# A change to a kernel

A Trainium2 kernel in Tile. Each change is traced through the code before it is run; then its result is given, and at the end why.

## The inputs

From the reference program:

~~~python
kernel_name = 'mk_gnn_ffn_d1_gnn_r8_071fa7'
~~~

The reference program's inputs, by name, type and shape:

~~~text
x: float32 [6250, 256]
src: int32 [100000]
dst: int32 [100000]
edge_attr_96: float32 [100000, 96]
L0_gnn_u: float32 [8, 64]
L0_gnn_W1: float32 [608, 1024]
L0_gnn_b1: float32 [1024]
L0_gnn_W2: float32 [1024, 256]
L0_gnn_b2: float32 [256]
L0_ffn_gate_w: float32 [256, 16]
L0_ffn_gate_b: float32 [16]
L0_ffn_w1: float32 [16, 256, 512]
L0_ffn_b1: float32 [16, 512]
L0_ffn_w2: float32 [16, 512, 256]
L0_ffn_b2: float32 [16, 256]
L0_ffn_gamma: float32 [256]
L0_ffn_beta: float32 [256]
~~~

## The kernel

This version passes the check below. Parts that the changes do not touch are left out, as marked.

~~~python
from contextlib import ExitStack
import concourse.bass as bass
import concourse.tile as tile
from concourse import mybir
from concourse.bass import IndirectOffsetOnAxis, ds
from concourse.masks import make_identity
from concourse._compat import with_exitstack
F32 = mybir.dt.float32
BF16 = mybir.dt.bfloat16
I32 = mybir.dt.int32
U32 = mybir.dt.uint32
AF = mybir.ActivationFunctionType
OP = mybir.AluOpType
# ... lines 14 to 16 left out
P = 125
PA = 80
RR = 8
GW = 2
WE = 20
WB = 5
JR = (6, 5, 5, 10, 21, 20, 28)
GR = (1, 1, 1, 2, 3, 2, 1)
# ... lines 25 to 27 left out
GS = 4
SB = 256
NA = 14
# ... lines 31 to 35 left out
XB = 5
# ... lines 37 to 42 left out
def kernel_body(
# ... lines 44 to 49 left out
    w1: bass.AP,
# ... lines 51 to 60 left out
):
    nc = tc.nc
    N, D = x.shape
    E, EF = edge.shape
    GF = u.shape[1]
    HID = w1.shape[1]
    NE = gate_w.shape[1]
    NT = N // P
# ... lines 69 to 71 left out
    HC = HID // 128
    FF = 512
    FC = FF // 128
    KC = (D + 3 * EF) // 128
    KR = D + 3 * EF - 128 * KC
# ... lines 77 to 79 left out
    NR = (2 * N - NE) // SB + NE
    NB = NA + NR
    DR = D + 7
    NG = (NT + GS - 1) // GS
    ER = EP * sum(JR)
    REG = [(ER - EP * sum(JR[:c + 1]), j) for c, j in enumerate(JR)]
    N0 = NT - GS * (NG - 1)
    GRP = [(GS * (NG - 1 - g), GS * (NG - 1 - g) + (GS if g else N0)) for g in range(NG)]
    assert N == NT * P and E == EJ * P and ER % (E // 100) == 0 and GW + sum(GR) == NG and sum(IB) == NG
    assert NA * SB <= N and NA + 3 <= NS <= NB and NR <= P
    assert KR == 32 and HC % 4 == 0 and GS * P <= 512 and NT <= GS * NE and wpack.shape[1] == WROW and D == DC * 128 and GF <= 128 and EF <= 128
    assert WE % (2 * WB) == 0 and WB * EF <= 512 and N0 == 2 and GW == 2 and P * GRP[GW - 1][0] <= EP * JR[0] <= ER // 2 and all(i == 1 for i in IB[:GW])
    dram = ctx.enter_context(tc.tile_pool(name="dram", bufs=1, space=DRAM))
    rows_d = dram.tile([ER, 2 * EF], F32, name="rows_d")
    carry_d = dram.tile([len(JR) * EP, 2 * EF], F32, name="carry_d")
    xg_d = dram.tile([NE * N, DR], F32, name="xg_d")
    y_d = dram.tile([NE * N, D], I32, name="y_d")
    def halves(o, i):
        return [(o[a:z], i[a:z]) for a, z in ((0, PA), (PA, P))]
    const = ctx.enter_context(tc.tile_pool(name="const", bufs=1))
    row_i = const.tile([128, 128], F32, name="row_i")
    nc.gpsimd.iota(row_i, pattern=[[1, 128]], base=0, channel_multiplier=0,
                   allow_small_or_imprecise_dtypes=True)
    part_i = const.tile([128, 1], F32, name="part_i")
    nc.gpsimd.iota(part_i, pattern=[[0, 1]], base=0, channel_multiplier=1,
# ... lines 105 to 109 left out
    node_i = const.tile([P, NT], F32, name="node_i")
    nc.gpsimd.iota(node_i, pattern=[[P, NT]], base=0, channel_multiplier=1,
                   allow_small_or_imprecise_dtypes=True)
    erow = const.tile([P, NE], F32, name="erow")
    nc.gpsimd.iota(erow, pattern=[[N, NE]], base=0, channel_multiplier=0, allow_small_or_imprecise_dtypes=True)
    before = const.tile([128, 128], F32, name="before")
    eps_t = const.tile([128, 1], F32, name="eps_t")
    nc.vector.memset(eps_t, EPS)
    meta = ctx.enter_context(tc.tile_pool(name="meta", bufs=1))
    ne_n = meta.tile([P, NT], F32, name="ne_n")
    rc_n = meta.tile([P, NT], F32, name="rc_n")
    cross = meta.tile([P, NT], F32, name="cross")
    gate_m = meta.tile([P, NT], F32, name="gate_m")
    first_i = meta.tile([P, NT], I32, name="first_i")
    next_i = meta.tile([P, NT], I32, name="next_i")
    cnt_f = meta.tile([P, NT], F32, name="cnt_f")
    gap = meta.tile([1, 1], F32, name="gap")
    M = meta.tile([P, NT + 1, NE], F32, name="M")
    wgt = ctx.enter_context(tc.tile_pool(name="wgt", bufs=1))
    w1x = wgt.tile([128, KC, HID], F32, name="w1x")
# ... lines 130 to 133 left out
    u0 = wgt.tile([GF, 1], F32, name="u0")
# ... lines 135 to 137 left out
    fill = wgt.tile([128, DR], F32, name="fill")
    star_f = wgt.tile([P, 1], F32, name="star_f")
    star_i = wgt.tile([1, 1], I32, name="star_i")
    slot_e = wgt.tile([P, NE], F32, name="slot_e")
    edges = ExitStack()
    di_p = edges.enter_context(tc.tile_pool(name="di_p", bufs=1, side="right"))
    keep = [di_p.tile([P, RR, j], F32, name="keep%d" % c) for c, j in enumerate(JR)]
    bar = [di_p.tile([P, RR, j], F32, name="bar%d" % c) for c, j in enumerate(JR)]
    kall = di_p.tile([P, len(JR), RR], F32, name="kall")
    chunks = []
    for c, j in enumerate(JR):
        k = -(-j // JS)
        cut = [j * i // k for i in range(k + 1)]
        chunks += [(c, cut[i], cut[i + 1] - cut[i]) for i in reversed(range(k))]
# ... lines 152 to 160 left out
    ix = edges.enter_context(tc.tile_pool(name="ix", bufs=1, side="right"))
    chp = edges.enter_context(tc.tile_pool(name="ch", bufs=1, side="right"))
    win1 = ExitStack()
    w1p = win1.enter_context(tc.tile_pool(name="win1", bufs=2, side="right"))
    banks = ctx.enter_context(ExitStack())
    eps = banks.enter_context(tc.tile_pool(name="eps", bufs=1, space=PSUM))
    mlp = ExitStack()
    ld = mlp.enter_context(tc.tile_pool(name="ld", bufs=2))
    ga = mlp.enter_context(tc.tile_pool(name="ga", bufs=4))
    wk = mlp.enter_context(tc.tile_pool(name="wk", bufs=2))
    htp = mlp.enter_context(tc.tile_pool(name="ht", bufs=HC + 1))
    gtp = mlp.enter_context(tc.tile_pool(name="gt", bufs=2))
    sm = mlp.enter_context(tc.tile_pool(name="sm", bufs=2))
    xall = ld.tile([P, XB, GS, DR], F32, name="xt", bufs=1)
    win0 = ExitStack()
    w0p = win0.enter_context(tc.tile_pool(name="win0", bufs=2))
    EP_ = {}
    def open_raw():
        win0.close()
        EP_["raw"] = edges.enter_context(tc.tile_pool(name="raw", bufs=JB))
    def open_rows():
        win1.close()
        EP_["rw"] = edges.enter_context(tc.tile_pool(name="rw", bufs=JB, side="right"))
    pTp = banks.enter_context(tc.tile_pool(name="pT", bufs=1, space=PSUM))
    accp = banks.enter_context(tc.tile_pool(name="acc", bufs=5, space=PSUM))
    pGp = banks.enter_context(tc.tile_pool(name="pG", bufs=1, space=PSUM))
# ... lines 187 to 189 left out
    misfit = ix.tile([1, 1], I32, name="misfit")
    shift = ix.tile([1, 1], I32, name="shift")
    early = w1p.tile([P, 2 * WE * EF], F32, name="w1")
    L100 = E // 100
    ids100 = early[:100, 0:L100 + WE].bitcast(I32)
    viol = early[:100, L100 + WE:3 * L100 + WE].rearrange("p (h k) -> p h k", h=2)
    limit = ix.tile([100, 1], F32, name="limit")
    low = ix.tile([100, 1], F32, name="low")
    dis = [ix.tile([P, RR * J + 1], I32, name="di%d" % c) for c, (e0, J) in enumerate(REG)]
    def load_all_ids():
        L = L100
        nc.vector.memset(ids100[:, L:], N)
        src = bass.AP(tensor=dst.tensor, offset=dst.offset, ap=[[L, 100], [1, L + WE]])
# ... lines 203 to 212 left out
    def mark_runs(c):
        J = JR[c]
# ... lines 215 to 220 left out
    def limits():
        nc.vector.tensor_scalar(low, part_i[:100], float(ER // L100), float(P * GRP[GW - 1][0]), op0=OP.is_equal, op1=OP.mult)
        nc.vector.memset(limit, 2.0 * N)
        at_p = ix.tile([100, 1], F32, name="at_p")
        for c in range(len(JR) - 1):
            lo, q = P * GRP[GW + sum(GR[:c + 1]) - 1][0], REG[c][0] // L100 - 1
            assert REG[c][0] % L100 == 0
            nc.vector.tensor_scalar(at_p, part_i[:100], float(q), float(lo - 2 * N), op0=OP.is_equal, op1=OP.mult)
            nc.vector.tensor_add(limit, limit, at_p)
    def check_order():
        L = L100
        nc.vector.tensor_tensor(viol[:, 0, :], ids100[:, 0:L], ids100[:, 1:L + 1], op=OP.is_gt)
        nc.vector.tensor_tensor(viol[:, 1, :], ids100[:, 0:L], ids100[:, WE:L + WE], op=OP.is_equal)
        nc.vector.scalar_tensor_tensor(viol[:, 1, :], ids100[:, 0:L], float(P * GRP[GW - 1][0]), viol[:, 1, :],
                                       op0=OP.is_ge, op1=OP.mult)
    def check_fit():
# ... lines 237 to 246 left out
        nc.vector.tensor_scalar(shift, bad[0:1, :], 1.0, float(EP * JR[0]), op0=OP.min, op1=OP.mult)
# ... lines 248 to 250 left out
    def rows_of(c):
        n, r0 = EP * JR[c], EP * sum(JR[:c])
        if c:
            return rows_d[r0:r0 + n, :]
        if not away:
            away.append(nc.sync.value_load(shift[0:1, 0:1], min_val=0, max_val=n))
        return rows_d[ds(away[0], n), :]
    away = []
    def steps():
        for i, (c, s, n) in enumerate(chunks):
# ... lines 261 to 267 left out
            for j in reversed(range(n)):
                x_j, su, mx = raw[:, :, j, :], rw[:, :, j, 0:EF], rw[:, :, j, EF:]
                if prev is None:
                    nc.scalar.copy(su, x_j)
                    nc.scalar.copy(mx, x_j)
                    prev = x_j, x_j
                else:
                    nc.vector.tensor_tensor(su, prev[0], keep[c][:, :, s + j, None].to_broadcast(bcast), op=OP.mult)
                    nc.vector.tensor_tensor(mx, prev[1], bar[c][:, :, s + j, None].to_broadcast(bcast), op=OP.min)
# ... lines 277 to 285 left out
            to = rows_of(c).rearrange("(p r j) f -> p r j f", p=P, j=J)
            for o, i_ in halves(to[:, :, s:s + n], rw[:, :, :n]):
# ... lines 288 to 292 left out
    def for_pe(fn):
        deferred.append((clock[0], fn))
# ... lines 295 to 298 left out
    def edge_stream():
# ... lines 300 to 306 left out
        for cost, whole, end in steps():
# ... lines 308 to 310 left out
            if end is not None:
# ... lines 312 to 324 left out
    def chain_runs(c):
# ... lines 326 to 328 left out
        def over_runs():
# ... lines 330 to 335 left out
            for h in range(2):
                nc.scalar.copy(ct[:, RR - 1, h * EF:(h + 1) * EF], run[h])
            for r in reversed(range(RR - 1)):
                to = ct[:, r, 0:EF], ct[:, r, EF:]
                nc.vector.scalar_tensor_tensor(to[0], run[0], kall[:, c, r:r + 1], prev[0][:, r, :], op0=OP.mult, op1=OP.add)
                nc.vector.scalar_tensor_tensor(to[1], run[1], kb[:, r:r + 1], prev[1][:, r, :], op0=OP.min, op1=OP.max)
                run = to
# ... lines 343 to 345 left out
        def to_features():
            over_runs.pk = pk = eps.tile([EF, 3, P], F32, name="ps")
            nc.tensor.transpose(pk[:, 0, :], kp[:, 0:1].to_broadcast([P, EF]), ident[:P, :P])
            for h in range(2):
                nc.tensor.transpose(pk[:, 1 + h, :], ct[:, 0, h * EF:(h + 1) * EF], ident[:P, :P])
        def over_partitions():
            pk = over_runs.pk
            st = chp.tile([EF, 2, P + 1], F32, name="st", bufs=2)
            for h in range(2):
                if chain[0] is None:
# ... lines 356 to 372 left out
        def to_runs():
            tmp = chp.tile([P, RR, EF], F32, name="tmp")
            for h, k, o0, o1 in ((0, kp, OP.mult, OP.add), (1, kb2, OP.min, OP.max)):
                cs = ct[:, :, h * EF:(h + 1) * EF]
                nc.vector.tensor_tensor(tmp, over_runs.pc[:, None, h * EF:(h + 1) * EF].to_broadcast([P, RR, EF]),
                                        k[:, :, None].to_broadcast([P, RR, EF]), op=o0)
# ... lines 379 to 385 left out
    dsx = early[:100, 3 * L100 + WE:3 * L100 + WE + QB * 100].rearrange("p (q k) -> p q k", k=100)
    b1r = ix.tile([P, NBK], F32, name="b1r")
    def block_starts():
        nc.vector.tensor_copy(dsf, ids100[:, 0:E // 100].rearrange("p (q k) -> p q k", k=KB)[:, :, 0])
        nc.vector.tensor_tensor(dsx, ident[:100, None, :100].to_broadcast([100, QB, 100]),
                                dsf[:, :, None].to_broadcast([100, QB, 100]), op=OP.mult)
        ps_b = eps.tile([P, NBK], F32, name="ps")
        nc.tensor.matmul(ps_b, ones[:100, :P], dsx.rearrange("p q k -> p (q k)"), start=True, stop=True)
        nc.scalar.copy(b1r, ps_b)
    nhalf = ix.tile([P, NT], F32, name="nhalf")
    acc1 = ix.tile([P, NT], F32, name="acc1")
    acc2 = ix.tile([P, NT], F32, name="acc2")
    blk_f = ix.tile([P, NT], F32, name="blk_f")
    blk_i = ix.tile([P, NT], I32, name="blk_i")
    rp = ix.tile([P, NT + 1], F32, name="rp")
    sh = ix.tile([P, P], F32, name="sh")
    wrap = ix.tile([P, P], F32, name="wrap")
    def more_constants():
        nc.vector.tensor_scalar(nhalf, node_i, -0.5, None, op0=OP.add)
        nc.vector.memset(rp[:, NT:], float(E))
        nc.vector.tensor_scalar(sh, row_i[:P, :P], 1.0, part_i[:P], op0=OP.add, op1=OP.is_equal)
        nc.vector.tensor_scalar(wrap, row_i[:P, :P], float(P - 1), None, op0=OP.is_equal)
        nc.vector.tensor_scalar(wrap, wrap, ident[:P, 0:1], None, op0=OP.mult)
        nc.vector.tensor_scalar(before, row_i, part_i, None, op0=OP.is_gt)
        nc.vector.memset(cnt_f, 0.0)
        nc.vector.memset(M[:, 0, :], 0.0)
    dst_b = dst.rearrange("(b k) -> b k", k=KB)
    def node_cols(b):
        g0 = sum(IB[:b])
        return GRP[g0 + IB[b] - 1][0], GRP[g0][1]
# ... lines 416 to 426 stand in the diff
                                         in_offset=IndirectOffsetOnAxis(ap=blk_i[:, t:t + 1], axis=0))
    gbs_ = {}
    def find_edge(t):
        junk = ix.tile([P, NBK], BF16, name="junk")
        nc.scalar.activation(junk[:, :KB], gbs_.pop(t), AF.Sign, scale=-1.0, bias=nhalf[:, t:t + 1],
                             accum_out=acc2[:, t:t + 1])
    ends = {}
    def bounds(b):
        a, z = node_cols(b)
        n = z - a
        cols = slice(a, z)
        nc.vector.tensor_scalar(rp[:, cols], acc2[:, cols], float(KB), 0.5, op0=OP.add, op1=OP.mult)
        nc.vector.scalar_tensor_tensor(rp[:, cols], blk_f[:, cols], float(KB), rp[:, cols], op0=OP.mult, op1=OP.add)
    def bounds_2(b):
        a, z = node_cols(b)
        n = z - a
        cols = slice(a, z)
        ends[b] = ps_e = pGp.tile([P, GS * NE], F32, name="pg")
        nc.tensor.matmul(ps_e[:, :n], sh, rp[:, cols], start=True, stop=False)
        nc.tensor.matmul(ps_e[:, :n], wrap, rp[:, a + 1:z + 1], start=False, stop=True)
    def counts(b):
# ... lines 448 to 451 left out
        nc.vector.scalar_tensor_tensor(cnt, cnt, nf, cnt_f[:, cols], op0=OP.mult, op1=OP.add)
# ... lines 453 to 455 left out
        if b < GW:
            nc.vector.tensor_scalar(nw[:, a - W0:z - W0], ne_n[:, cols], nf, None, op0=OP.mult)
    W0 = GRP[GW - 1][0]
    nw = ix.tile([P, NT - W0], F32, name="nw")
    win_i = ix.tile([P, NT - W0], I32, name="win_i")
    flat = edge.rearrange("e f -> (e f)")[:, None]
    base = []
    def index_windows(g):
        a, z = GRP[g]
        n = z - a
        def tmp(name):
            return ix.tile([P, GS * max(IB)], F32, name=name)[:, 0:n]
        end, at_f, thr = tmp("end"), tmp("f"), tmp("m")
        nc.vector.tensor_copy(end, ends[g][:, :n])
        ends[g] = end
        nc.vector.tensor_scalar(at_f, end, float(-WE), 0.0, op0=OP.add, op1=OP.max)
        nc.vector.tensor_scalar(win_i[:, a - W0:z - W0], at_f, float(EF), None, op0=OP.mult)
        nc.vector.tensor_sub(thr, rp[:, a:z], at_f)
        G[g]["mk"] = mk = ix.tile([P, GS, 2, WE], F32, name="mk", bufs=2)
        nc.vector.tensor_tensor(mk[:, :n, 0], row_i[:P, None, 0:WE].to_broadcast([P, n, WE]),
                                thr[:, :, None].to_broadcast([P, n, WE]), op=OP.is_ge)
        nc.vector.tensor_scalar(mk[:, :n, 1], mk[:, :n, 0], 2.0, -1.0, op0=OP.mult, op1=OP.add)
        nc.vector.tensor_scalar(mk[:, :n, 1], mk[:, :n, 1], BIG, None, op0=OP.mult)
        G[g]["at"] = ld.tile([P, GS, 128 * (KC - DC + 1)], F32, name="at")
    def take_window(g, i, w):
        j = GRP[g][0] - W0 + i
        nc.gpsimd.indirect_dma_start(out=w.rearrange("p k f -> p (k f)"), out_offset=None, in_=flat,
                                     in_offset=IndirectOffsetOnAxis(ap=win_i[:, j:j + 1], axis=0))
        G[g].setdefault("win", []).append(w)
    def cut_window(g, i, k0, k1, to):
        to = cuts[0] if to is None else to
# ... lines 487 to 492 stand in the diff
        n = WE
        while n > 1:
            h = n // 2
            o = out if n == 2 else w[:, 0:h, :]
            if n % 2:
                nc.vector.tensor_tensor(w[:, 0, :], w[:, 0, :], w[:, n - 1, :], op=op)
            nc.vector.tensor_tensor(o, w[:, 0:h, :] if n > 2 else w[:, 0, :], w[:, h:2 * h, :] if n > 2 else w[:, 1, :], op=op)
            n = h
    def sum_window(g, i, cut, half):
        if half == 0:
            G[g].setdefault("pw", []).append(acc(P)[:, 0:WB * EF])
        n = WE // WB // 2
# ... lines 505 to 507 left out
    def sum_half(g, i, half):
        sum_window(g, i, cuts[0], half)
    def add_window(g, i):
        nc.vector.tensor_reduce(G[g]["at"][:, i, 0:EF], G[g]["pw"][i].rearrange("p (k f) -> p f k", f=EF), AX.X, OP.add)
    def max_window(g, i):
        w = G[g]["win"][i]
        nc.vector.tensor_tensor(w, w, G[g]["mk"][:, i, 1, :, None].to_broadcast([P, WE, EF]), op=OP.min)
        over_window(w, G[g]["at"][:, i, EF:2 * EF], OP.max)
    def mask_window(g, i):
        gi = G[g]["at"][:, i, 0:2 * EF]
        j = GRP[g][0] - W0 + i
        nc.vector.scalar_tensor_tensor(gi, gi, nw[:, j:j + 1], base[0][:, j, :], op0=OP.mult, op1=OP.add)
    def mean(at, rc):
        n = EF - KR
        nc.scalar.activation(at[:, 2 * EF:2 * EF + n], at[:, 0:n], AF.Copy, scale=rc)
        nc.scalar.activation(at[:, 2 * EF + n:].rearrange("p (q f) -> p q f", q=4),
                             at[:, None, n:EF].to_broadcast([P, 4, KR]), AF.Copy, scale=rc)
# ... lines 525 to 527 left out
    def index_nodes(b):
# ... lines 529 to 537 left out
        f, e0, J, q0, m = tmp("f"), tmp("e0"), tmp("J"), tmp("q0"), tmp("m")
        nc.vector.tensor_scalar(f, rp[:, cols], float(E - 1), None, op0=OP.min)
        nc.vector.memset(e0, float(REG[0][0]))
        nc.vector.memset(J, float(JR[0]))
        nc.vector.memset(q0, 0.0)
        for k in range(1, c + 1):
            nc.vector.tensor_scalar(m, f, float(REG[k - 1][0]), None, op0=OP.is_lt)
            for t, d in ((e0, REG[k][0] - REG[k - 1][0]), (J, JR[k] - JR[k - 1]), (q0, EP)):
                nc.vector.scalar_tensor_tensor(t, m, float(d), t, op0=OP.mult, op1=OP.add)
        q, q_i, rj = tmp("q"), tmp("q_i", I32), tmp("rj")
# ... lines 548 to 559 left out
        nc.vector.tensor_scalar(m, q, float(EP), -2.0 * EP, op0=OP.is_equal, op1=OP.mult)
        nc.vector.tensor_add(q, q, m)
        nc.vector.tensor_add(q, q, q0)
        nc.vector.tensor_scalar(next_i[:, cols], q, nf, 0.0, op0=OP.mult, op1=OP.max)
        nc.vector.scalar_tensor_tensor(m, e0, -2.0, f, op0=OP.mult, op1=OP.add)
        nc.vector.scalar_tensor_tensor(m, J, float(-EP), m, op0=OP.mult, op1=OP.add)
        nc.vector.tensor_scalar(m, m, float(ER), None, op0=OP.add)
        nc.vector.tensor_sub(m, m, node_i[:, cols])
        nc.vector.scalar_tensor_tensor(first_i[:, cols], m, nf, node_i[:, cols], op0=OP.mult, op1=OP.add)
    G = [{} for _ in GRP]
    def take_x(g):
        a, z = GRP[g]
        xt = xall[:, g % XB]
        nc.sync.dma_start(xt[:, :z - a, 0:D], x[a * P:z * P].rearrange("(i p) d -> p i d", p=P))
        G[g]["xt"] = xt
    def stats_x(g, half):
        a, z = GRP[g]
        n, xt = z - a, G[g]["xt"]
        if half == 0:
            G[g]["mv"] = sm.tile([P, GS, 2], F32, name="mva")
        for i in range(n)[half * 2:half * 2 + 2]:
            bs = sm.tile([P, 6], F32, name="bsa")
            nc.vector.bn_stats(bs, xt[:, i, 0:D])
            nc.vector.bn_aggr(G[g]["mv"][:, i, :], bs)
    def root_x(g):
        n = GRP[g][1] - GRP[g][0]
        G[g]["rs"] = rs = sm.tile([P, GS], F32, name="rsa")
        nc.scalar.activation(rs[:, :n], G[g]["mv"][:, :n, 1], AF.Sqrt, bias=eps_t[:P])
# ... lines 588 to 594 left out
    def norm_x(g):
        n = GRP[g][1] - GRP[g][0]
        G[g]["xn"] = xn = wk.tile([P, GS, D], F32, name="xn", bufs=1)
        for i in range(n):
            nc.scalar.activation(xn[:, i, :], G[g]["xt"][:, i, 0:D], AF.Identity, scale=G[g]["rs"][:, i:i + 1],
# ... lines 600 to 606 left out
    def add_b2(g):
        n = GRP[g][1] - GRP[g][0]
        xt = G[g]["xt"]
        nc.vector.tensor_tensor(xt[:, :n, 0:D], xt[:, :n, 0:D], b2b[:, None, :].to_broadcast([P, n, D]), op=OP.add)
    def take_edges(c, g, i):
        t = GRP[g][0] + i
        if i == 0:
            G[g]["at"] = ld.tile([P, GS, 128 * (KC - DC + 1)], F32, name="at")
        nc.gpsimd.indirect_dma_start(out=G[g]["at"][:, i, 0:2 * EF], out_offset=None,
                                     in_=rows_d[0:EP * sum(JR[:c + 1]), :],
# ... lines 617 to 631 left out
        nc.scalar.activation(gi, gi, AF.Copy, scale=ne_n[:, t:t + 1])
        mean(G[g]["at"][:, i, :], rc_n[:, t:t + 1])
    def turn(g, k):
        n = GRP[g][1] - GRP[g][0]
        if "inT" not in G[g]:
            G[g]["inT"] = wk.tile([128, KC + 1, GS * P], F32, name="inT")
        pT = pTp.tile([128, GS * P], F32, name="pT")
        for i in range(n):
            if k < DC:
                src = G[g]["xn"][:, i, k * 128:(k + 1) * 128]
# ... lines 642 to 644 left out
        nc.scalar.copy(G[g]["inT"][:, k, :n * P], pT[:, :n * P])
    def hidden(g, m):
        n = GRP[g][1] - GRP[g][0]
        inT = G[g]["inT"]
        def part(m, ks):
            for k in ks:
                nc.tensor.matmul(G[g]["pH"][m % 4][:, :n * P], w1x[:, k, m * 128:(m + 1) * 128], inT[:, k, :n * P],
# ... lines 652 to 660 left out
        for i in range(2):
            part(m // 4 * 4 + 2 * q + i, range(DC, KC))
        if q == 0:
            return
        for q in range(4):
            rows_q = slice(q * KR, (q + 1) * KR)
            nc.tensor.matmul(G[g]["pH"][q][:, :n * P], w1r[rows_q, m // 4, :], inT[rows_q, KC, :n * P],
# ... lines 668 to 686 left out
    def root_b(g):
        n = GRP[g][1] - GRP[g][0]
        nc.scalar.activation(G[g]["xt"][:, :n, D + 5], G[g]["mvb"][:, :n, 1], AF.Sqrt, bias=eps_t[:P])
    def scale_b(g):
# ... lines 691 to 695 left out
        nc.scalar.copy(xt[:, :n, D + 4], node_i[:, a:z])
    def turn_b(g, k):
        n = GRP[g][1] - GRP[g][0]
        if k == 0:
            G[g]["gT"] = gtp.tile([128, DC, GS * P], F32, name="gT", bufs=1)
# ... lines 701 to 703 left out
        nc.scalar.copy(G[g]["gT"][:, k, :n * P], pT[:, :n * P])
# ... lines 705 to 711 left out
    def choose(g):
# ... lines 713 to 715 left out
        nc.vector.tensor_tensor(lg[:, :n], G[g]["pL"][:, :n * NE].rearrange("p (i e) -> p i e", e=NE),
                                G[g]["xt"][:, :n, D + 5:D + 6].to_broadcast([P, n, NE]), op=OP.mult)
        nc.vector.tensor_tensor(lg[:, :n], lg[:, :n], gbs[:, None, :].to_broadcast([P, n, NE]), op=OP.add)
# ... lines 719 to 724 left out
    def rank(g):
        a, z = GRP[g]
        n, m0 = z - a, NT - z
# ... lines 728 to 730 left out
        nc.vector.tensor_tensor(mk[:, :n], i2[:, :n, :, None].to_broadcast([P, n, 2, NE]),
                                slot_e[:, None, None, :].to_broadcast([P, n, 2, NE]), op=OP.is_equal)
# ... lines 733 to 737 left out
    def rank_2(g):
        a, z = GRP[g]
        n, m0, mm = z - a, NT - z, G[g]["mm"]
# ... lines 741 to 744 left out
    def place(g):
# ... lines 746 to 748 left out
        nc.vector.tensor_tensor(rk[:, :n], G[g]["pR"][:, :n * NE].rearrange("p (i e) -> p i e", e=NE),
                                erow[:, None, :].to_broadcast([P, n, NE]), op=OP.add)
        nc.vector.tensor_tensor(mk[:, :n], mk[:, :n], rk[:, :n, None, :].to_broadcast([P, n, 2, NE]), op=OP.mult)
        posf = gtp.tile([P, GS, 2], F32, name="posf")
        nc.vector.tensor_reduce(posf[:, :n], mk[:, :n], AX.X, OP.add)
        G[g]["pos"] = pos = gtp.tile([P, GS, 2], I32, name="pos_i", bufs=3)
        nc.vector.tensor_copy(pos[:, :n], posf[:, :n])
        w0, w1 = xt[:, :n, D], xt[:, :n, D + 1]
        nc.vector.tensor_scalar(w1, dv[:, :n], 1.0, None, op0=OP.add)
        nc.vector.reciprocal(w0, w1)
        nc.vector.tensor_mul(w1, w0, dv[:, :n])
        nc.vector.tensor_copy(xt[:, :n, D + 2], posf[:, :n, 1])
        nc.vector.tensor_add(xt[:, :n, D + 3], posf[:, :n, 0], posf[:, :n, 1])
    def send(g, i):
        for k in range(2):
            d = nc.gpsimd.indirect_dma_start(out=xg_d[:, :],
# ... lines 765 to 768 left out
            nc.gpsimd.memset(gap, 0.0)
# ... lines 770 to 784 left out
    def open_experts():
        edges_until(len(JR) - 1)
        assert next(stream, None) is None
        edges.close()
        MB["pools"] = pools = ExitStack()
        for nm, bufs in (("tb", 1), ("wa", 1), ("xg", 10), ("bk", 2), ("yb", 4)):
            MB[nm] = pools.enter_context(tc.tile_pool(name=nm, bufs=bufs, side="right"))
        tb = MB["tb"]
        MB["half"] = half = tb.tile([128, 2], F32, name="half_i")
        nc.gpsimd.iota(half, pattern=[[-2 * N, 2]], base=0, channel_multiplier=-4 * N, allow_small_or_imprecise_dtypes=True)
        MB["tab_a"] = tb.tile([1, NA], I32, name="tab_a")
        MB["tab"] = tb.tile([1, 2, NR], I32, name="tab")
        MB["pair"] = pair = tb.tile([128, 2], F32, name="pair_i")
        nc.gpsimd.iota(pair, pattern=[[1, 2]], base=0, channel_multiplier=2, allow_small_or_imprecise_dtypes=True)
        MB["seen"] = tb.tile([128, NR], F32, name="seen")
        MB["at"] = tb.tile([128, NR, 2], F32, name="at_row")
        MB["more"] = tb.tile([1, 1], I32, name="more")
        for nm in ("cnt_e", "full", "nbf", "cum", "ge", "own"):
            MB[nm] = tb.tile([NR, NE], F32, name=nm)
        MB["nbi"] = tb.tile([NR, NE], I32, name="nbi")
# ... lines 805 to 813 left out
    def count_full():
        count_rows(NT - GRP[-2][1])
    def count_all():
        count_rows(NT)
    def take_full():
# ... lines 819 to 822 left out
        nc.vector.tensor_scalar(full[:, 0:1], nbi[:, 0:1], float(NA), None, op0=OP.min)
        top = MB["q"][0:1]
        nc.vector.tensor_scalar(top, full[0:1, 0:1], -1.0, 0.0, op0=OP.add, op1=OP.max)
        nc.vector.tensor_scalar(MB["tab_a"], row_i[0:1, 0:NA], top, float(SB), op0=OP.min, op1=OP.mult)
    def table_rest():
        cnt, nbf, nbi, full, cum = (MB[nm] for nm in ("cnt_e", "nbf", "nbi", "full", "cum"))
        nc.vector.tensor_copy(cnt, MB["pc"])
        nc.vector.tensor_scalar(nbi, cnt, float(SB - 1), None, op0=OP.add)
# ... lines 831 to 834 left out
        nc.vector.tensor_scalar(MB["more"], cum[0:1, NE - 1:], float(NA - NS), 0.0, op0=OP.add, op1=OP.max)
# ... lines 836 to 847 left out
    def table_rest_2():
# ... lines 849 to 851 left out
        nc.vector.tensor_scalar(q, q, float(-SB), None, op0=OP.add)
        nc.vector.tensor_scalar(q, q, 0.0, None, op0=OP.max)
        nc.vector.tensor_scalar(skip, cum[:, NE - 1:], part_i[:NR], float(SB), op0=OP.is_le, op1=OP.mult)
        nc.vector.scalar_tensor_tensor(skip, jc, float(SB), skip, op0=OP.mult, op1=OP.add)
        nc.vector.tensor_scalar(jc, jc, float(SB), q, op0=OP.mult, op1=OP.min)
        nc.vector.tensor_sub(skip, skip, jc)
        nc.vector.scalar_tensor_tensor(er[:, 1:2], er[:, 0:1], float(N), jc, op0=OP.mult, op1=OP.add)
        swap(er[:, 0:1], er[:, 0:1])
    def table_rest_3():
# ... lines 861 to 865 left out
        for k, of in enumerate((MB["skip"], MB["er"][:, 1:2])):
            nc.tensor.matmul(ps[:, k], of.to_broadcast([NR, 128]), ident[:NR, :NR], start=True, stop=True)
        nc.vector.tensor_scalar(MB["seen"], ps[:, 0], float(2 * N), None, op0=OP.mult)
        nc.vector.tensor_tensor(MB["at"], ps[:, 1, :, None].to_broadcast([128, NR, 2]),
                                MB["pair"][:, None, :].to_broadcast([128, NR, 2]), op=OP.add)
    def open_final():
        mlp.close()
        MB["gy"] = ctx.enter_context(tc.tile_pool(name="gy", bufs=GB))
        MB["wp"] = ctx.enter_context(tc.tile_pool(name="wp", bufs=4))
    BL = [{} for _ in range(NB)]
    def load_rows(b):
        if b < NA:
            r = nc.sync.value_load(MB["tab_a"][0:1, b:b + 1], min_val=0, max_val=(NA - 1) * SB)
            e = nc.sync.value_load(star_i[0:1, 0:1], min_val=0, max_val=NE - 1) if b == 0 else None
        else:
            e = nc.sync.value_load(MB["tab"][0:1, 0, b - NA:b - NA + 1], min_val=0, max_val=NE - 1)
            r = nc.sync.value_load(MB["tab"][0:1, 1, b - NA:b - NA + 1], min_val=0, max_val=NE * N - SB)
        BL[b]["r"] = r
        BL[b]["xb"] = xb = MB["xg"].tile([128, 2, DR], F32, name="xb")
        nc.sync.dma_start(xb, xg_d[ds(r, SB), :].rearrange("(p h) d -> p h d", h=2))
        BL[b]["e"] = e
    def load_weights(b):
# ... lines 888 to 893 left out
        nc.sync.dma_start(eb, eb2[ds(e, 1), :].to_broadcast([128, D]))
        BL[b]["wt"] = wt = pool.tile([128, WROW], F32, name="wt")
        nc.sync.dma_start(wt, wpack[ds(e * 128, 128), :])
    def norm_block(b):
        xb = BL[b]["xb"]
        BL[b]["xn"] = xn = MB["bk"].tile([128, 2, D], F32, name="xnb", bufs=3)
        for h in range(2):
            nc.scalar.activation(xn[:, h, :], xb[:, h, 0:D], AF.Identity, scale=xb[:, h, D + 5:D + 6], bias=xb[:, h, D + 6:D + 7])
    def turn_block(b):
        xn = BL[b]["xn"]
        pX = pTp.tile([128, DC, 2, 128], F32, name="pT")
        for k in range(DC):
            for h in range(2):
                nc.tensor.transpose(pX[:, k, h, :], xn[:, h, k * 128:(k + 1) * 128], ident)
        BL[b]["xT"] = xT = MB["bk"].tile([128, DC, SB], F32, name="xT", bufs=3)
        copy = nc.vector.tensor_copy if b < NA else nc.scalar.copy
        copy(xT, pX.rearrange("p k h r -> p k (h r)"))
    def own_place(b):
        xb = BL[b]["xb"]
        BL[b]["xe"] = xe = MB["bk"].tile([128, 2, D], F32, name="xe")
        nc.vector.tensor_tensor(xe, BL[b]["xn"], BL[b]["eb"][:, None, :].to_broadcast([128, 2, D]), op=OP.add)
        w0, w1, pos1, both, node = (xb[:, :, D + k] for k in range(5))
        BL[b]["w"] = w = MB["xg"].tile([128, 2], F32, name="w_b")
        if b < NA:
            nc.vector.scalar_tensor_tensor(w, pos1, float(N), w1, op0=OP.is_ge, op1=OP.add)
            nc.vector.tensor_tensor(w, w, w0, op=OP.min)
# ... lines 920 to 923 left out
        nc.vector.tensor_add(w, w, w1)
        nc.vector.tensor_tensor(w, w, w0, op=OP.min)
# ... lines 926 to 929 left out
        BL[b]["from"] = from_i = MB["xg"].tile([128, 2], I32, name="from_i")
        nc.vector.scalar_tensor_tensor(from_i, late, float(NE * N), other, op0=OP.mult, op1=OP.add)
        nc.vector.scalar_tensor_tensor(late, late, float(2 * N), node, op0=OP.mult, op1=OP.add)
        BL[b]["to"] = to_i = MB["xg"].tile([128, 2], I32, name="to_i")
# ... lines 934 to 945 left out
    def store_y(b):
        r, yb = BL[b]["r"], BL[b]["yb"]
        d = nc.sync.dma_start(y_d[ds(r, SB), :].rearrange("(p h) d -> p h d", h=2), yb.bitcast(I32))
        tc.declare_no_dep(d.ins, group="taken", reason="rows taken so far were written by earlier blocks")
    def take_partners(b):
# ... lines 951 to 953 left out
        for h in range(2):
            d = nc.gpsimd.indirect_dma_start(out=g[:, h, :].bitcast(I32), out_offset=None, in_=y_d[:, :],
                                             in_offset=IndirectOffsetOnAxis(ap=BL[b]["from"][:, h:h + 1], axis=0),
                                             bounds_check=NE * N - 1, oob_is_err=False)
            tc.add_to_no_dep_group("taken", d.ins)
            nc.gpsimd.memset(gap, 0.0)
# ... lines 960 to 968 left out
    def root_y(b):
        rs, nb, mv, xb = BL[b]["rs"], BL[b]["nb"], BL[b]["mv"], BL[b]["xb"]
        nc.scalar.activation(rs, mv[:, :, 1], AF.Sqrt, bias=eps_t)
# ... lines 972 to 977 left out
    def finish(b):
        g, xb = BL[b]["g"], BL[b]["xb"]
        nc.vector.tensor_tensor(xb[:, :, 0:D], xb[:, :, 0:D], MB["btb"][:, None, :].to_broadcast([128, 2, D]), op=OP.add)
        nc.vector.tensor_tensor(g, g, MB["gmb"][:, None, :].to_broadcast([128, 2, D]), op=OP.mult)
# ... lines 982 to 984 left out
    def send_out(b, h):
        d = nc.gpsimd.indirect_dma_start(out=out[:, :],
                                         out_offset=IndirectOffsetOnAxis(ap=BL[b]["to"][:, h:h + 1], axis=0),
                                         in_=BL[b]["g"][:, h, :], in_offset=None, bounds_check=N - 1, oob_is_err=False)
        tc.declare_no_dep(d.ins, group="back", reason="each row has a place of its own")
        tc.add_to_no_dep_group("back", d.ins)
        nc.gpsimd.memset(gap, 0.0)
    due = {"weigh": [], "stats": [], "root": [], "norm": [], "finish": []}
    def up_to(kind, fn, last, after=None):
        while due[kind] and due[kind][0] <= last:
            c = due[kind].pop(0)
            fn(c)
# ... lines 997 to 1022 left out
            turn_block(b + 1)
    def run_block(b, end):
        wt = BL[b]["wt"]
        left = end - 1 - b
        up_to("weigh", weigh, b - 1, "stats" if b > NA else None)
        if b + AHEAD < end and "xb" not in BL[b + AHEAD]:
            load_rows(b + AHEAD)
        if b + WAHEAD < end and "wt" not in BL[b + WAHEAD]:
# ... lines 1031 to 1038 stand in the diff
            first_layer(b + 1, 0)
        if left > 1:
# ... lines 1041 to 1046 stand in the diff
            take_partners(b)
        up_to("finish", finish, b - 3 + near[2])
        up_to("stats", stats_y, b - 2 + near[0], "root")
        if not left:
            up_to("root", root_y, b, "norm")
            up_to("norm", norm_y, b, "finish")
            up_to("finish", finish, b)
        hb = BL[b]["hb"]
        last = b == end - 1
        pY = [acc()[:, 0:D] for _ in range(2)] if last else [acc().rearrange("p (h d) -> p h d", h=2)]
        for h in range(2):
            to = pY[h] if last else pY[0][:, h, :]
            for m in range(FC):
                nc.tensor.matmul(to, hb[:, m, h * 128:(h + 1) * 128], wt[:, W2O + m * D:W2O + (m + 1) * D],
# ... lines 1061 to 1064 left out
    def run_rest(b):
        xb, xe, g, pY, w = (BL[b][k] for k in ("xb", "xe", "g", "pY", "w"))
        assert not any(due.values())
# ... lines 1068 to 1070 left out
        nc.vector.tensor_tensor(xb[:, :, 0:D], xb[:, :, 0:D], MB["btb"][:, None, :].to_broadcast([128, 2, D]), op=OP.add)
        def added(h):
            nc.vector.tensor_add(g[:, h, :], yb[:, h, :], g[:, h, :])
        def spread(h):
# ... lines 1075 to 1077 left out
            nc.scalar.activation(rs[:, h:h + 1], mv[:, h, 1:2], AF.Sqrt, bias=eps_t)
# ... lines 1079 to 1097 left out
    def at_slot(T, fn, *a, cost=0.0):
        tasks.append((T, len(tasks), fn, a, cost))
    stream = edge_stream()
    cuts = []
# ... lines 1102 to 1109 left out
    region = [None] * GW + [c for c, k in enumerate(GR) for _ in range(k)]
    for g, (a, z) in enumerate(GRP):
# ... lines 1112 to 1116 left out
    for g, (a, z) in enumerate(GRP):
        B, n = SLOTS * g, z - a
        if g:
            if g > 1:
                at_slot(max(0, B - 17), take_x, g)
                after = 5 if g == GW else 0
                at_slot(B - 14 + after, stats_x, g, 0, cost=1.2)
                at_slot(B - 13 + after, stats_x, g, 1, cost=1.2)
            if g > 1:
                at_slot(B - 11 + after, root_x, g)
                at_slot(B - 10 + after, scale_x, g, cost=0.5)
            at_slot(B - 9 + (4 if g == GW else 0), norm_x, g)
            for i in range(n):
                if g >= GW:
                    late = 3 if g == GW else 0
# ... lines 1132 to 1139 stand in the diff
                    at_slot(2 * i + 2, mask_window, g, i, cost=0.4)
                    at_slot(min(2 * i + 5, SLOTS - 2), mean_window, g, i)
            at_slot(B - (4 if g == GW else 7), keep_x, g)
            at_slot(B - (2 if g == GW else 4), add_b2, g, cost=1.1)
            for k in range(DC):
                at_slot(B - (4 if g == GW else 6) + k, turn, g, k)
            for i in range(n if g >= GW else 0):
                at_slot(B - (4 if g == GW else 6) + i // 2, join_edges, g, i, cost=0.6)
                at_slot(B - (4 if g == GW else 5) + i // 2, mask_edges, g, i)
            for k in range(DC, KC + 1):
# ... lines 1150 to 1173 left out
    for b in range(3):
        at_slot(T - 2, norm_block, b)
# ... lines 1176 to 1182 left out
    assert 1.6 * (NA - AHEAD) > 15 and 1.6 * (NA - WAHEAD) > 16
    for b in range(GW, len(IB)):
        a, z = node_cols(b)
        U = max(0, SLOTS * (sum(IB[:b]) - 1) - 10 - (z - a))
        for i, t in enumerate(reversed(range(a, z))):
            if b > GW:
                at_slot(U + i, find_block, t)
            at_slot(U + i + GS + 3, find_edge, t)
        for t0 in range(z - GS, a - GS, -GS):
            t1 = t0 + GS
            at_slot(U + z - t1 + GS, take_blocks, max(t0, a), t1, cost=0.5)
        T = max(0, SLOTS * sum(IB[:b]) - (9 if b == GW else 12))
        early = 0 if b == GW else 2
        at_slot(T - early, bounds, b, cost=0.4)
        at_slot(T, bounds_2, b)
        at_slot(T + 1, index_nodes, b, cost=4.0)
# ... lines 1199 to 1204 stand in the diff
    at_slot(2, add_b2, 0)
    at_slot(4, fill_rows)
    at_slot(6, find_star)
# ... lines 1208 to 1219 stand in the diff
        nc.gpsimd.dma_start(u0, u[0:1].rearrange("a g -> g a"))
        nc.gpsimd.dma_start(b1c, b1.rearrange("(k p) -> p k", p=128))
    def loads_3():
        nc.sync.dma_start(b2b, bass.AP(tensor=b2.tensor, offset=b2.offset, ap=[[0, P], [1, D]]))
        nc.sync.dma_start(gws, gate_w.rearrange("(k p) e -> p k e", p=128))
        nc.sync.dma_start(gbs, bass.AP(tensor=gate_b.tensor, offset=gate_b.offset, ap=[[0, P], [1, NE]]))
    def global_part():
        ps_u = eps.tile([128, HC], F32, name="ps")
        for m in range(HC):
            nc.tensor.matmul(ps_u[:, m:m + 1], w1u[:, m * 128:(m + 1) * 128], u0, start=True, stop=True)
        nc.vector.tensor_add(c1, ps_u, b1c)
    def centre_gate():
        ps_g = eps.tile([128, NE], F32, name="ps")
        for k in range(DC):
            nc.tensor.matmul(ps_g, ones, gws[:, k, :], start=(k == 0), stop=(k == DC - 1))
        for k in range(DC):
            nc.vector.scalar_tensor_tensor(gws[:, k, :], ps_g, -1.0 / D, gws[:, k, :], op0=OP.mult, op1=OP.add)
    def windows_of(t, n):
        return [t[:, h * WE * EF:(h + 1) * WE * EF].rearrange("p (k f) -> p k f", f=EF) for h in range(n)]
    a, z = GRP[0]
# ... lines 1240 to 1275 stand in the diff
            with tc.For_i(0, EJ, 1) as i:
                nc.vector.memset(et[:, EF:], 1.0)
                nc.sync.dma_start(et[:, 0:EF], edge[ds(i * P, P), :])
# ... lines 1279 to 1334 stand in the diff
        for k in range(DC):
            turn(0, k)
        for i in range(z - a):
            cut = (cut_w, cut_x)[i]
            cut_window_2(0, i, WE // 2, WE, cut)
            cut_window(0, i, 0, WE // 2, cut)
            for half in range(2):
# ... lines 1342 to 1349 left out
        for k in range(DC, KC + 1):
            turn(0, k)
        cuts += [cut_x]
# ... lines 1353 to 1361 left out
        for slot, _, fn, args, cost in tasks:
            while slot > T:
                tell_pe()
                while credit > 0 and T >= SLOTS * (GW - 1) - 3:
                    cost_e = next(stream, None)
                    if cost_e is None:
# ... lines 1368 to 1374 left out
            if fn is take_edges:
                edges_until(args[0])
            fn(*args)
# ... lines 1378 to 1381 left out
    with tc.If(nc.values_load(MB["more"][0:1, 0:1]) != 0):
        with tc.manual_schedule():
# ... lines 1384 to 1388 left out
            for b in range(NS, min(NB, NS + 3)):
                norm_block(b)
# ... lines 1391 to 1396 left out
def kernel(x, src, dst, edge_attr_96, L0_gnn_u, L0_gnn_W1, L0_gnn_b1, L0_gnn_W2, L0_gnn_b2,
# ... lines 1398 to 1410 left out
    given = {
        "x": x, "dst": dst, "edge": edge_attr_96, "u": L0_gnn_u, "w1": L0_gnn_W1, "b1": L0_gnn_b1,
# ... lines 1413 to 1421 left out
    args.append(nc.dram_tensor("out_0_dram", _np.shape(x), _mybir.dt.float32, kind="ExternalOutput").ap())
# ... lines 1423 to 1426 left out
~~~

## The check

Each version is built for the chip and then run in the instruction-level simulator with its race detector on. The run must end, and the outputs must be finite and agree with the reference within bounds. A version can fail by a data race, a semaphore race, a deadlock, NaN or inf, wrong values, a read of memory that it has not written, or a refusal by the build. The simulator fills memory that was never written with NaN and refuses most reads of bytes that still belong to an earlier tile. Tile gives a tile its slot at its first write; tiles of one tag take their slots in the order in which the code first writes them, while other ready work may be reordered; a deadlock over slots is found when the kernel is built.

## Change 1, to the kernel above

~~~diff
--- before.py
+++ after.py
@@ -416,11 +416,14 @@
     def find_block(t):
         junk = ix.tile([P, NBK], BF16, name="junk")
         nc.scalar.activation(junk, b1r, AF.Sign, scale=-1.0, bias=nhalf[:, t:t + 1], accum_out=acc1[:, t:t + 1])
-    def take_blocks(a, z):
+    def take_blocks(a, z, apart=False):
         cols = slice(a, z)
         nc.vector.tensor_scalar(blk_f[:, cols], acc1[:, cols], float(NBK), 0.5, op0=OP.add, op1=OP.mult)
         nc.vector.tensor_scalar(blk_f[:, cols], blk_f[:, cols], -1.0, 0.0, op0=OP.add, op1=OP.max)
         nc.vector.tensor_copy(blk_i[:, cols], blk_f[:, cols])
+        if not apart:
+            gather_blocks(a, z)
+    def gather_blocks(a, z):
         for t in reversed(range(a, z)):
             gbs_[t] = ix.tile([P, KB], I32, name="gb", bufs=6)
             nc.gpsimd.indirect_dma_start(out=gbs_[t], out_offset=None, in_=dst_b,
@@ -487,6 +490,7 @@
         for k in range(k0, k1):
             nc.scalar.activation(to[:, k, :], G[g]["win"][i][:, k, :], AF.Copy, scale=G[g]["mk"][:, i, 0, k:k + 1])
     def cut_window_2(g, i, k0, k1, to):
+        to = cuts[0] if to is None else to
         nc.vector.tensor_tensor(to[:, k0:k1, :], G[g]["win"][i][:, k0:k1, :],
                                 G[g]["mk"][:, i, 0, k0:k1, None].to_broadcast([P, k1 - k0, EF]), op=OP.mult)
     def over_window(w, out, op):
@@ -1031,8 +1035,6 @@
             load_weights(b + WAHEAD)
         near = [left <= n for n in SOON]
         up_to("root", root_y, b - 3 + near[1], "norm")
-        if left > 2:
-            norm_block(b + 3)
         first_layer(b, 1)
         up_to("norm", norm_y, b, "finish")
         if left:
@@ -1041,6 +1043,8 @@
             turn_block(b + 2)
         if left:
             own_place(b + 1)
+        if left > 2:
+            norm_block(b + 3)
         if b in beside:
             beside[b]()
         if b >= NA:
@@ -1132,8 +1136,8 @@
                     at_slot(B - 10 + late + i // 2, take_edges, region[g], g, i)
                     at_slot(B - 9 + late + i // 2, take_carry, region[g], g, i)
                 else:
-                    for h in range(2):
-                        at_slot(2 * i + h, cut_window, g, i, h * WE // 2, (h + 1) * WE // 2, None)
+                    for h, fn in enumerate((cut_window, cut_window_2)):
+                        at_slot(2 * i, fn, g, i, h * WE // 2, (h + 1) * WE // 2, None)
                         at_slot(2 * i + 1 + h, sum_half, g, i, h)
                     at_slot(2 * i + 1, max_window, g, i, cost=4.7)
                     at_slot(2 * i + 2, add_window, g, i, cost=0.9)
@@ -1199,6 +1203,7 @@
         at_slot(T + 1, counts, b, cost=1.0)
     def fill_rows():
         nc.vector.memset(fill[:, D + 1:D + 5], 4.0 * NE * N)
+        nc.vector.memset(fill, 0.0)
         for h in range(SB // 128):
             nc.gpsimd.dma_start(xg_d.rearrange("(e n) d -> n e d", n=N)[h * 128:(h + 1) * 128],
                                 fill[:, None, :].to_broadcast([128, NE, DR]))
@@ -1208,12 +1213,11 @@
     at_slot(6, lambda: centre_gate())
     at_slot(SLOTS * (GW - 1) - 3, open_rows)
     def loads_1():
-        take_x(0)
-        nc.sync.dma_start(w1x, w1[0:KC * 128].rearrange("(k p) h -> p k h", p=128))
+        take_x(1)
         for q in range(4):
             nc.sync.dma_start(w1r[q * KR:(q + 1) * KR],
                               w1[KC * 128:KC * 128 + KR].rearrange("k (j m n) -> k m j n", m=4, n=128)[:, q])
-        take_x(1)
+        nc.sync.dma_start(w1x, w1[0:KC * 128].rearrange("(k p) h -> p k h", p=128))
         load_ids(0)
     def loads_2():
         nc.gpsimd.dma_start(w1u, w1[D + 3 * EF:D + 3 * EF + GF])
@@ -1240,36 +1244,56 @@
     a1, z1 = GRP[1]
     base.append(chp.tile([P, RR, 2 * EF], F32, name="ct").rearrange("p r f -> p (r f)")[:, 0:(NT - W0) * 2 * EF]
                 .rearrange("p (t f) -> p t f", f=2 * EF))
-    w1u = wk.tile([P, GS, D], F32, name="xn", bufs=1).rearrange("p i d -> p (i d)")[:GF, 0:HID]
+    w1u = xall[:, 2].rearrange("p i d -> p (i d)")[:GF, 0:HID]
     cut_x = windows_of(xall[:, XB - 2:].rearrange("p b i d -> p (b i d)"), 1)[0]
     cut_w = w2s[:P].rearrange("p k d -> p (k d)")[:, 0:WE * EF].rearrange("p (k f) -> p k f", f=EF)
     with tc.manual_schedule():
+        take_x(0)
         load_all_ids()
         loads_1()
         nc.gpsimd.memset(base[0], 0.0)
         loads_2()
         more_constants()
+        nc.scalar.copy(gap, eps_t[0:1])
+        block_starts()
         limits()
-        nc.scalar.copy(gap, eps_t[0:1])
-        nc.vector.memset(fill, 0.0)
-        block_starts()
-        check_order()
         for t in reversed(range(a, z)):
             find_block(t)
         take_blocks(a, z)
         for t in reversed(range(a1, z1)):
             find_block(t)
+        check_order()
+        take_blocks(a1, z1)
+        stats_x(0, 0)
+        for t in reversed(range(a, z)):
+            find_edge(t)
+        bounds(0)
+        bounds_2(0)
+        index_windows(0)
+        for i in range(z - a):
+            take_window(0, i, windows_of(w0p.tile([P, WE * EF], F32, name="w0"), 1)[0])
         check_fit()
-        take_blocks(a1, z1)
+        stats_x(1, 0)
+        for t in reversed(range(a1, z1)):
+            find_edge(t)
+        stats_x(1, 1)
+        bounds(1)
+        bounds_2(1)
+        index_windows(1)
+        for h in range(2):
+            for w in windows_of(w1p.tile([P, 2 * WE * EF], F32, name="w1"), 2):
+                take_window(1, len(G[1].get("win", [])), w)
         bad_v = nc.values_load(misfit[0:1, 0:1])
     with tc.If(bad_v != 0):
-        NC = (KC + 1) * GS * P - 1
+        NC = 10 * P
+        assert NC + P <= (KC + 1) * GS * P and N % NC == 0
         space = chp.tile([P, RR, EF], F32, name="tmp").rearrange("p r f -> p (r f)")
         et, ob = space[:, 0:EF + 1], space[:, P:P + 2 * (EF + 1)].rearrange("p (h f) -> p h f", h=2)
         far, df = space[0:1, P:2 * P], space[0:1, 3 * P:4 * P]
-        dt_ = space[0:1, 4 * P:5 * P].bitcast(I32)
+        dt_, first = space[0:1, 4 * P:5 * P].bitcast(I32), space[0:1, 5 * P:5 * P + 1]
         dst_v = dst.rearrange("(a b) -> a b", b=P)
-        for lo in range(0, N, NC):
+        nc.vector.memset(first, 0.0)
+        with tc.For_i(0, N, NC) as lo:
             sums = [wk.tile([128, KC + 1, GS * P], F32, name="inT").rearrange("p k n -> p (k n)")[:EF + 1] for _ in range(2)]
             nc.vector.memset(sums[0], 0.0)
             nc.vector.memset(sums[1], -BIG)
@@ -1279,56 +1303,36 @@
                 nc.sync.dma_start(dt_, dst_v[ds(i, 1), :])
                 pt = pTp.tile([128, GS * P], F32, name="pT")[:EF + 1, :P]
                 nc.tensor.transpose(pt, et, ident[:P, :P])
-                nc.vector.tensor_scalar(df, dt_, float(-lo), None, op0=OP.add)
+                nc.vector.tensor_scalar(df, dt_, first, None, op0=OP.subtract)
                 nc.vector.tensor_scalar(far, df, 0.0, float(2 * N), op0=OP.is_lt, op1=OP.mult)
                 nc.vector.tensor_add(df, df, far)
                 nc.vector.tensor_scalar(dt_, df, float(NC), None, op0=OP.min)
-                with tc.For_i(0, P, 5) as j0:
-                    for j in range(5):
-                        v = nc.vector.value_load(dt_[0:1, ds(j0 + j, 1)], min_val=0, max_val=NC)
-                        for h, op in ((0, OP.add), (1, OP.max)):
-                            nc.vector.tensor_tensor(sums[h][:, ds(v, 1)], sums[h][:, ds(v, 1)], pt[:, ds(j0 + j, 1)], op=op)
-            for n0 in range(0, min(NC, N - lo), P):
-                n = min(P, NC - n0, N - lo - n0)
+                with tc.For_i(0, P, 1) as j:
+                    v = nc.vector.value_load(dt_[0:1, ds(j, 1)], min_val=0, max_val=NC)
+                    for h, op in ((0, OP.add), (1, OP.max)):
+                        nc.vector.tensor_tensor(sums[h][:, ds(v, 1)], sums[h][:, ds(v, 1)], pt[:, ds(j, 1)], op=op)
+            with tc.For_i(0, NC, P) as n0:
                 po = acc(P)[:, 0:D]
                 for h in range(2):
-                    nc.tensor.transpose(po[:n, h * (EF + 1):(h + 1) * (EF + 1)], sums[h][:, n0:n0 + n],
+                    nc.vector.tensor_copy(sums[h][:, NC:NC + P], sums[h][:, ds(n0, P)])
+                    nc.tensor.transpose(po[:, h * (EF + 1):(h + 1) * (EF + 1)], sums[h][:, NC:NC + P],
                                         ident[:EF + 1, :EF + 1])
-                nc.scalar.copy(ob[:n].rearrange("p h f -> p (h f)"), po[:n, 0:2 * (EF + 1)])
-                nc.sync.dma_start(rows_d[lo + n0:lo + n0 + n, :].rearrange("p (h f) -> p h f", h=2), ob[:n, :, 0:EF])
-                for t in range((lo + n0) // P, (lo + n0 + n - 1) // P + 1):
-                    q0, q1 = max(lo + n0, t * P), min(lo + n0 + n, (t + 1) * P)
-                    nc.sync.dma_start(cnt_f[q0 - t * P:q1 - t * P, t:t + 1], ob[q0 - lo - n0:q1 - lo - n0, 0, EF:])
+                nc.scalar.copy(ob.rearrange("p h f -> p (h f)"), po[:, 0:2 * (EF + 1)])
+                nc.sync.dma_start(rows_d[ds(lo + n0, P), :].rearrange("p (h f) -> p h f", h=2), ob[:, :, 0:EF])
+                nc.sync.dma_start(xg_d[ds(lo + n0, P), 0:1], ob[:, 0, EF:])
+            nc.vector.tensor_scalar(first, first, float(NC), None, op0=OP.add)
+        nc.sync.dma_start(cnt_f, xg_d[0:N, 0:1].rearrange("(t p) o -> p (t o)", p=P))
         nc.sync.dma_start(base[0], rows_d[W0 * P:NT * P].rearrange("(i p) f -> p i f", p=P))
         nc.vector.tensor_scalar(nw, cnt_f[:, W0:], 1.0, None, op0=OP.min)
-        for t in range(NT - W0):
-            nc.vector.tensor_scalar(base[0][:, t, :], base[0][:, t, :], nw[:, t:t + 1], None, op0=OP.mult)
+        nc.vector.tensor_tensor(base[0], base[0], nw[:, :, None].to_broadcast([P, NT - W0, 2 * EF]), op=OP.mult)
     with tc.manual_schedule():
-        global_part()
-        stats_x(0, 0)
-        for t in reversed(range(a, z)):
-            find_edge(t)
-        bounds(0)
-        bounds_2(0)
-        index_windows(0)
-        for i in range(z - a):
-            take_window(0, i, windows_of(w0p.tile([P, WE * EF], F32, name="w0"), 1)[0])
         root_x(0)
+        root_x(1)
         counts(0)
-        for t in reversed(range(a1, z1)):
-            find_edge(t)
         scale_x(0)
         norm_x(0)
-        bounds(1)
-        bounds_2(1)
-        index_windows(1)
-        for h in range(2):
-            for w in windows_of(w1p.tile([P, 2 * WE * EF], F32, name="w1"), 2):
-                take_window(1, len(G[1].get("win", [])), w)
-        stats_x(1, 0)
-        stats_x(1, 1)
-        root_x(1)
         scale_x(1)
+        global_part()
         loads_3()
         for t in reversed(range(*node_cols(GW))):
             find_block(t)
~~~

### Trace

1. Hunks in order.
   - `take_blocks` gains `apart`, and its gather loop moves to `gather_blocks` (tag "gb", 6 slots).
   - `cut_window_2` accepts `to=None`.
   - `run_block`: `norm_block(b + 3)` moves after `own_place(b + 1)` (tag "xnb", 3 slots).
   - Group 1 cuts: the second half is done by `cut_window_2`, in slot `2 * i`.
   - `fill_rows`: a whole-tile memset of `fill` is added, and the early one is dropped later in the diff.
   - `loads_1`: the DMA order changes, and `take_x(0)` is hoisted.
   - `w1u` becomes a view of `xall[:, 2]`.
   - Window work of groups 0 and 1 (`find_edge`, `bounds`, `index_windows`, `take_window`) moves in front of the `If`. `counts(0)` stays behind it.
   - The fallback inside the `If` becomes runtime loops with `NC = 10 * P`.
   - `global_part` comes later.

2. `take_blocks`. Printed calls leave `apart=False`, so `gather_blocks(a, z)` runs at once. `cols` is used only before the split, and `gather_blocks` uses `a`, `z`, `blk_i` and `gbs_`. Group 0 has 2 columns (`N0 == 2`) and group 1 has 4, so 6 "gb" tiles fill the 6 slots, and `find_edge` pops them in order. Nothing is lost.

3. Sizes. `GW + sum(GR)` = 2 + 11 = 13 = NG. `N0 = NT - 48 = 2` gives NT = 50 and N = 6250. The new assert needs 6250 % 1250 = 0, which holds with 5 trips. The build goes past it if `(KC + 1) * 500 >= 1375`, so KC >= 2 suffices.

4. Cuts of group 1. At slot 0 both halves of `cuts[0]` are written for i = 0. `sum_half` half 0 is at slot 1 and half 1 at slot 2. The cut for i = 1 is at slot 2 too. `at_slot` carries `len(tasks)` as its second key, and half 1 of i = 0 is registered first. If the omitted sort keeps that key, the sum precedes the overwrite in code, and Tile adds the WAR wait. `max_window`, which overwrites `w`, is at slot 1, after both cuts. This closes.

5. `norm_block(b + 3)`. With 3 "xnb" slots it takes the slot of block b. `own_place(b)` was called one trip earlier, in `run_block(b - 1)`, and `turn_block(b)` earlier still. No printed later reader of that block's `xn` remains, so the slot is free.

6. `w1u` in `xall[:, 2]`. `loads_2` writes it and `global_part` reads it in the second manual section. `cut_x` uses `xall[:, XB - 2:]`, that is slots 3 and 4; `take_x(0)` and `take_x(1)` use 0 and 1. `take_x(2)` is a task issued after `global_part`, and it overwrites the same tile, so the dependency is tracked. No overlap.

7. The `early` tile. `ids100`, `viol` and `dsx` live in the first "w1" tile of a pool with bufs=2. Group 1 now takes two more "w1" tiles, and the second of them needs the slot of `early`. `block_starts` and `check_order` come earlier in the code, and so does `check_fit`, the likely last reader of `viol`. That slot is released in time.

8. `fill_rows`. The lines are `nc.vector.memset(fill[:, D + 1:D + 5], 4.0 * NE * N)` and then `nc.vector.memset(fill, 0.0)`. The second covers the first, so the DMA into `xg_d` carries 0 in w1, pos1, both and node. In `own_place`, a padding row then has node = 0, and `late` becomes `late * 2N + node`, from which a left-out line makes `to_i`. If the omitted line for `late` gives 0, `send_out` writes such a row to out[0], where the marker kept it beyond `bounds_check=N - 1`. Whether a block reads padding depends on an expert holding under 256 rows, because the table clips starts with `q`. Likely wrong values, dependent on data and on omitted lines.

9. Slots of the moved window work. `index_windows` has `ix.tile([P, GS * max(IB)], F32, name=name)` with names "end", "f", "m", in pool `ix` with bufs=1. Tag follows name here: the `eps` pool has bufs=1 and holds `ps_b`, `ps_u`, `ps_g`, `pk`, all named "ps", and eps 1 + pT 1 + acc 5 + pG 1 = 8 banks, all of PSUM. So "end" has one slot.

10. Who holds "end"? `nc.vector.tensor_copy(end, ends[g][:, :n])` writes it, then `ends[g] = end` keeps it for a use beyond `index_windows`. Inside that function `at_f` is its last reader. The function that needs a run's end after `bounds_2` is `counts(b)`, which forms `cnt` (lines 448 to 451 are left out) and then does `cnt * nf + cnt_f`. A count is end minus `rp`, and for b < GW the PSUM reference has been replaced by this SBUF tile. So `counts(0)` is taken to read the first "end"; the printed purpose of `ends[g] = end` has no other visible user.

11. Order before: `index_windows(0)`, windows, `root_x(0)`, `counts(0)`, ..., `index_windows(1)`. The first "end" was read before the second was written. Order after: `index_windows(0)`, `take_window`, `check_fit`, ..., `bounds_2(1)`, `index_windows(1)`, group 1 windows, then `values_load`, the `If`, `root_x(0)`, `root_x(1)`, `counts(0)`.

12. By hand: Vector writes end(0) into the only slot. At `index_windows(1)`, Vector's copy into end(1) is a first write and needs the slot. The slot is released only after every accessor of end(0), `counts(0)` among them. `counts(0)` is Vector work later in the code, behind the `If`, and each section is under a `tc.manual_schedule()` of its own; the trace assumes that nothing lifts it ahead. If so, the copy waits for the release, the release for `counts(0)`, and `counts(0)` stands behind the copy on the same queue. A cycle.

13. Could other tiles escape similarly? "mk" has bufs=2 and "at" (`ld`) has bufs=2, so two groups fit. "f" and "m" are dead after each call. The "pg" PSUM bank is freed by the copy into "end" before `bounds_2(1)`. Only "end" closes a cycle.

14. Fallback. `first` advances by NC per outer trip: 0, 1250, ..., 5000. `sums[h][:, NC:NC + P]` takes columns 1250 to 1374 as staging, after the trash column NC = 1250 has served. `cnt_f` is read back from `xg_d` in the order written. No fault shows.

15. Weighing. The single "end" slot blocks at build on every schedule, given that `counts(0)` reads it. The wiped markers in `fill` come second, at run time and data dependent. The forecast is a deadlock over the "end" slot, reported at build, with wrong output rows as the runner-up should `counts` not read that tile.

Verdict before the run: it deadlocks (chance of passing: 5 in 100).

### Result

The version failed with a data race.

~~~text
RaceCondition: Single-core race (core 0)
WRITE(out_0_dram) without proper synchronization with prior op WRITE(out_0_dram) that updates DMASW4_49 to 576, but this WRITE only waited on DMASW4_49 >= 560. Both are SDMA packets (numbered per (queue, engine) ring, over the whole run, in the order their producers registered them): prior is packets on SWDGE queue 0 (qPoolDynamic) engines 0,1,2,3,4,5,6,7,8,9,10,11,12,13,14,15 (#284 on engine 0); current is packets on SWDGE queue 0 (qPoolDynamic) engines 0,1,2,3,4,5,6,7,8,9,10,11,12,13,14,15 (#285 on engine 0): the two DMAs spray these bytes over their engines differently (or the simulator doe [cut]
Prior Instruction I-8395 :  PL DMACopy wait:S[DVE_49]>=2041 out=[dt.float32@out_0_dram_set:[[256, 6250], [1, 256]]] in=[dt.float32@g_8037_set:[[512, 128], [1, 256]], dt.int32@to_i_7917_set:[[2, 128], [1, 1]], R[Pool_val_6249_8393]] queue=qPoolDynamic mode=Copy oob_is_err=False cce_op=AluOpType.bypass single_packet=False ant_dge_precooked=False  update:S[DMASW4_49]+=16
Current Instruction I-8399 :  PL DMACopy wait:S[DMASW5_49]>=560 out=[dt.float32@out_0_dram_set:[[256, 6250], [1, 256]]] in=[dt.float32@g_8037_set+256:[[512, 128], [1, 256]], dt.int32@to_i_7917_set+1:[[2, 128], [1, 1]], R[Pool_val_6249_8397]] queue=qPoolDynamic mode=Copy oob_is_err=False cce_op=AluOpType.bypass single_packet=False ant_dge_precooked=False  update:S[DMASW5_49]+=16
~~~

## Trying a fix

Step 8 found this, though it expected wrong values. I-8395 and I-8399 are the two `send_out` halves of one block (`g_8037_set`, `to_i_7917_set`, offsets 0 and +256/+1), undeclared to each other by group "back". The memset of all of `fill` must precede the marker memset.

~~~diff
--- before.py
+++ after.py
@@ -1203,6 +1203,6 @@
         at_slot(T + 1, counts, b, cost=1.0)
     def fill_rows():
+        nc.vector.memset(fill, 0.0)
         nc.vector.memset(fill[:, D + 1:D + 5], 4.0 * NE * N)
-        nc.vector.memset(fill, 0.0)
         for h in range(SB // 128):
             nc.gpsimd.dma_start(xg_d.rearrange("(e n) d -> n e d", n=N)[h * 128:(h + 1) * 128],
~~~

With the markers written last, a padding row's node is 4 * NE * N, beyond `bounds_check=N - 1`, so `send_out` drops it and each remaining row has its own place, as group "back" declares. Both memsets stay in `fill_rows`, on one engine, ahead of the DMAs into `xg_d`; no tile or slot is added. The remaining risk is a second fault that this race hid, perhaps in the moved window work or in the rewritten fallback. Chance of passing: 88 in 100.

The patched version passed the check.

The pass confirms that the order of the two memsets was the fault. The patch cures it, with no wait added and nothing of the change given up; the zeroing stays in `fill_rows`. That `send_out` drops every padding row rests partly on left-out lines for `late`. The phrase "undeclared to each other" in the cause is wrong: `tc.declare_no_dep(d.ins, group="back", ...)` declares the halves independent. The fallback is not proven by this, and the patched version was not run on a chip.

## Why change 1 failed

The deciding rule comes from the code: the waiver "each row has a place of its own" holds only while in-bounds places are distinct. Before the change, `fill` was zeroed in the first manual section, ahead of the markers.

The output on a chip would likely be wrong: the Trainium skill says that DMAs are not ordered across the 16 engines, and that an index repeated within one DMA keeps one writer's data, so the real row 0 may be lost.

The trace in hindsight. Step 8 found the wiped markers and followed them to `out[0]`, but stopped at one wrong value. It never counted the writers or opened the waiver in `send_out`. The "(p h) d -> p h d" layout puts neighbouring rows in h = 0 and h = 1, so two adjacent padding rows of a block give both halves place 0, which makes unordered writes. That `late` is 0 for such rows rests on left-out lines; the race and the passing patch agree with it.

Step 12 is false in its conclusion, and so are step 13 where it says that "end" closes a cycle and step 15 in its forecast of a deadlock. Step 9 gave "end" one slot by its name, and step 10 took `counts(0)` to read the SBUF "end" tile although the lines forming `cnt` were not in view. Step 15 then had it block on every schedule, given only that reading. The failing version was built and ran, and the patched version passes with the moved window work and `counts(0)` where the change put them. Which assumption broke, the result does not say.

Step 15 therefore ranked a guess above a contradiction visible in two adjacent printed lines.

To carry over. When a change reorders or adds a write over a tile whose columns hold out-of-bounds markers, follow the erased marker to every scatter that relies on it. Count how many rows now share an in-bounds place, within one scatter and between scatters that are declared independent.
